# A change to a kernel

A Trainium2 kernel in raw Bass. Each change is traced through the code before it is run; then its result is given, and at the end why.

## The inputs

The reference program's inputs, by name, type and shape:

~~~text
x: float32 [4, 256, 256]
ctx_512: float32 [4, 256, 64]
L0_xattn_W0: float32 [8, 64, 32]
L0_xattn_a_self0: float32 [8, 32]
L0_xattn_a_neigh0: float32 [8, 32]
L0_xattn_b0: float32 [8, 32]
L0_xattn_W1: float32 [8, 256, 32]
L0_xattn_a_self1: float32 [8, 32]
L0_xattn_a_neigh1: float32 [8, 32]
L0_xattn_b1: float32 [8, 32]
L0_ffn_w_router: float32 [256, 8]
L0_ffn_w_gate: float32 [8, 256, 512]
L0_ffn_w_up: float32 [8, 256, 512]
L0_ffn_w_down: float32 [8, 512, 256]
L1_xattn_Wq: float32 [64, 64]
L1_xattn_Wk: float32 [64, 64]
L1_xattn_gamma_raw: float32 []
L1_ffn_ln1_w: float32 [256]
L1_ffn_ln2_w: float32 [256]
L1_ffn_Wq: float32 [256, 4096]
L1_ffn_Wk: float32 [256, 512]
L1_ffn_Wv: float32 [256, 512]
L1_ffn_Wo: float32 [4096, 256]
L1_ffn_Wr: float32 [256, 32]
L1_ffn_expert_bias: float32 [32]
L1_ffn_Wg: float32 [32, 256, 128]
L1_ffn_Wu: float32 [32, 256, 128]
L1_ffn_Wd: float32 [32, 128, 256]
L1_ffn_Wsg: float32 [256, 128]
L1_ffn_Wsu: float32 [256, 128]
L1_ffn_Wsd: float32 [128, 256]
~~~

## The kernel

This version passes the check below. Parts that the changes do not touch are left out, as marked.

~~~python
from contextlib import ExitStack
import numpy as np
import concourse.bass as bass
from concourse import mybir
P = 128
B, N, D = 4, 256, 256
T = B * N // P
NT = N // P
HC = D // P
FC = 64
GH, GO = 8, 32
E0, I0, K0 = 8, 512, 2
E1, I1, K1 = 32, 128, 8
TOPK = int(N * 0.3)
NH, KV, HD = 32, 4, 128
REP = NH // KV
EPS = 1e-5
# ... lines 18 to 23 left out
RING = 6
O_RING = 6
# ... lines 26 to 36 left out
X = mybir.AxisListType.X
def split_product(pe, out, lhs, rhs, first, last):
    pe.matmul(out, lhs[0], rhs[0], start=first, stop=False)
    pe.matmul(out, lhs[0], rhs[1], start=False, stop=False)
    return pe.matmul(out, lhs[1], rhs[0], start=False, stop=last)
def bcast(ap, where, count):
    return ap.unsqueeze(where).to_broadcast(
        list(ap.shape[:where]) + [count] + list(ap.shape[where:]))
class Chain:
    def __init__(self, eng, sem):
        self.eng, self.sem, self.n = eng, sem, 0
    def link(self, ins):
        self.n += 1
        ins.then_inc(self.sem, 1)
        self.eng.wait_ge(self.sem, self.n)
# ... lines 52 to 65 stand in the diff
          Wg, Wu, Wd, ident_in, ind_in, rope_q, rope_k, causal_in, before_in, out):
    with ExitStack() as ctx:
        def sb(name, shape, dt=F32):
            return ctx.enter_context(nc.sbuf_tensor(name, shape, dt))
        def sem(name):
            return ctx.enter_context(nc.semaphore(name))
        bank = [ctx.enter_context(nc.psum_tensor(f"bank{i}", [P, 512], F32)) for i in range(8)]
        xs = sb("xs", [P, T, D])
        actT = sb("actT", [P, HC, B * N])
        norm = sb("norm", [P, T, D])
        kv = sb("kv", [P, 2, B * N])
        ident = sb("ident", [P, P])
        stats = sb("stats", [P, T, 6])
        mv = sb("mv", [P, T, 2])
        sd = sb("sd", [P, T])
        rstd = sb("rstd", [P, T])
        mv3 = sb("mv3", [P, T, 2])
        sd3 = sb("sd3", [P, 2, T])
        rstd3 = sb("rstd3", [P, 2, T])
        blend = sb("blend", [P, 2, T])
        eps = sb("eps", [P, 2])
        sq = sb("sq", [P, D])
        lnw = sb("lnw", [P, 2, HC])
        rq = sb("rq", [P, 2, N])
        rk = sb("rk", [P, 2, N])
        causal = sb("causal", [P, 2 * P])
        wqk = sb("wqk", [FC, 2, FC])
        sim = sb("sim", [P, T, N])
        x3 = sim
# ... lines 95 to 97 left out
        route = sb("route", [P, 6, T, E1])
        rcol = sb("rcol", [P, 4, T])
        padded = sb("padded", [P, T, 16])
        kept = sb("kept", [P, T, 16])
        rtop = sb("rtop", [P, T, 8])
        wt1 = sb("wt1", [P, E1 + 1, T])
        wr0 = sb("wr0", [P, HC, E0])
        wr1 = sb("wr1", [P, HC, E1])
        eb = sb("eb", [P, E1])
# ... lines 107 to 115 left out
        early = ctx.enter_context(ExitStack())
        def sb_early(name, shape, dt=F32):
# ... lines 118 to 151 left out
        def sb_sparse(name, shape, dt=F32):
            return sparse.enter_context(nc.sbuf_tensor(name, shape, dt))
# ... lines 154 to 156 left out
        hid = sb_sparse("hid", [P, 2, I0])
        yg = sb_sparse("yg", [P, 3, D])
        sb_sparse("ahead", [P, 2 * HC * (REP + 1) * HD])
        before = sb_sparse("before", [P, P + TILES])
# ... lines 161 to 168 left out
        last = sb_sparse("last", [P, 2, T])
        slot = sb_sparse("slot", [P, K0, T], I32)
        w_tok = sb_sparse("w_tok", [P, K0, T])
# ... lines 172 to 191 stand in the diff
        gathered = ctx.enter_context(ExitStack())
        ytok = gathered.enter_context(nc.sbuf_tensor("ytok", [P, K0, T, D], F32))
        gathered.close()
        wo_r = sb("wo_r", [P, 2, 2, REP, D], F32R)
# ... lines 196 to 199 left out
        pmin = sb("pmin", [P, 4, 2])
        psum_ = sb("psum_", [P, 4, 2])
# ... lines 202 to 207 stand in the diff
        down_w = sb("down_w", [P, 2, I1 // P, D])
        x_rows = nc.dram_tensor("x_rows", (TILES * P, D), F32, kind="Internal").ap()
        y_rows = nc.dram_tensor("y_rows", (TILES * P, D), F32, kind="Internal").ap()
        S = {n: sem(n) for n in (
# ... lines 212 to 223 left out
            "adj_bias", "z_ready", "z_copied", "z_rest", "z_pool", "z_dve", "edge_done", "alpha_done", "alphaT_ready",
            "alphaT_act", "alphaT_dve", "av_done", "g_norm", "g_max", "g_exps", "g_elu",
# ... lines 226 to 232 stand in the diff
            "s_ready", "s_shift", "p_exp", "p_inv", "p_norm", "pT_ready", "pT_copied",
            "o_ready", "o_high", "o_copied", "o_used", "wo_added", "nought_set",
            "out_done")}
        expert_in = {1: (S["moe_in0"], S["moe_in1"])}
        mix = {
            1: dict(E=E1 + 1, IC=I1 // P, scale=1.0, wt=wt1, gu=S["gu1"], silu=S["silu1"],
                    hid=S["hid1"], down=S["down1"], acc=S["acc1"], whi=S["whi1"], wlo=S["wlo1"],
                    hidf=S["hidf1"], hidh=S["hidh1"], src=(Wg, Wu, Wd)),
# ... lines 241 to 261 left out
        Q_BANK, S_BANK, PT_BANK, O_BANK, W_BANK = bank[0:2], bank[2:4], bank[4], bank[5], bank[6:8]
        BLOCKS = 2 * KV
        BU = 2 * REP
        AU = BLOCKS * BU
        JOBS = REP + 2
# ... lines 267 to 272 stand in the diff
        def job_in(k, lag=0):
            n = next((n for n in range(BLOCKS * JOBS) if n // JOBS * BU + JOB_AT[n % JOBS] == k - lag), None)
            return None if n is None else (n, *divmod(n, JOBS))
# ... lines 276 to 388 left out
        def _(pe):
# ... lines 390 to 495 left out
            def turn_norm(which, w=None):
                for t in range(T + 2):
                    if t < T:
                        pe.wait_ge(S["norm_done"], which * T + t + 1)
                        if which * T + t >= 2:
                            pe.wait_ge(S["normT_copied"], which * T + t - 1)
                        for c in range(HC):
                            mm = pe.transpose(bank[t % 2][:, c * P:c * P + P], norm[:, t, c * P:c * P + P], ident[:])
                        mm.then_inc(S["normT_ready"], 1)
                    if w is not None and t >= 2:
                        E = w.shape[2]
                        pe.wait_ge(S["normT_copied"], which * T + t - 1)
                        for c in range(HC):
                            mm = pe.matmul(bank[2][:, (t - 2) * E:(t - 1) * E], actT[:, c, (t - 2) * P:(t - 1) * P],
# ... lines 510 to 554 stand in the diff
                pe.wait_ge(S["before_in"], 16)
                pe.wait_ge(S["chosen_done"], 1)
                pe.matmul(bank[3][:, 0:T * E0], before[:, 0:P], marks, start=True, stop=False)
# ... lines 558 to 562 left out
            def sparse_mixture():
                GB, UB, XB, HB, YB = bank[0:2], bank[2:4], bank[4], bank[5], bank[6:8]
# ... lines 565 to 596 left out
                def down(j):
                    pe.wait_ge(S["hgT_copied"], j + 1)
                    if j >= 2:
                        pe.wait_ge(S["y_copied"], j - 1)
                    for c in range(I0 // P):
                        mm = pe.matmul(YB[j % 2][:, 0:D], hgT[:, j % 2, c, :], flat_w[:, bass.ds(ats[j] + (2 * GU + c * D), D)],
                                       start=c == 0, stop=c == I0 // P - 1)
                    mm.then_inc(S["y_ready"], 1)
# ... lines 605 to 635 left out
            def attention():
# ... lines 637 to 689 left out
                def project_out(u):
                    blk, g, half, r, b2 = unit_of(u)
# ... lines 692 to 694 left out
                    if r == 0 and blk >= 1:
                        pe.wait_ge(S["wo_added"], 2 * (blk - 1) + b2 + 1)
                    if u < 2:
                        pe.wait_ge(S["normT_copied"], 2 * T)
# ... lines 699 to 707 left out
                for k in range(FIRST, END):
                    if 0 <= k - 2 < AU:
                        turn(k - 2)
                    if 0 <= k + 1 < AU:
# ... lines 712 to 717 stand in the diff
                        project_out(k - 5)
                    for t in {-1: (4, 5), 1: (6, 7)}.get(k, ()):
# ... lines 720 to 723 left out
            turn_norm(0, wr0)
            rank_slots()
            sparse_mixture()
            symmetric()
# ... lines 728 to 735 stand in the diff
            def roots(src, scale):
                act.activation(sd[:], src, ACT.Sqrt, bias=eps[:, 0:1], scale=scale).then_inc(S["sd_done"], 1)
            def graph_attention():
                FEAT, ZB, PTB = bank[0], bank[2:4], bank[4:6]
                def copy_z(k):
# ... lines 741 to 743 left out
                    act.activation(alpha[:, k % RING, :], ZB[k % 2][:], ACT.Copy, scale=NEG if k % 2 else 1.0).then_inc(S["z_copied"], 1)
                def copy_features(r):
                    act.wait_ge(S["feat_ready"], NT * (r + 1))
                    act.activation(feat[r % 2].rearrange("p u c -> p (u c)"), FEAT[:], ACT.Copy
                                   ).then_inc(S["feat_copied"], 1)
                def exps(k):
                    act.wait_ge(S["edge_done"], k + 1)
                    for nt in range(NT):
                        ins = act.activation(alpha[:, k % RING, nt * N:nt * N + N], alpha[:, k % RING, nt * N:nt * N + N],
# ... lines 753 to 769 left out
                for k in range(LAST):
# ... lines 771 to 776 left out
                    if (j := quad_at(k, 1)) is not None:
# ... lines 778 to 810 stand in the diff
                    act.wait_ge(S["xg_turned"], j + 1)
                    if j >= 2:
                        act.wait_ge(S["up_ready"], j - 1)
                    act.activation(xgT[:, j % 2].rearrange("p c n -> p (c n)"), XB[:, j % 2 * D:j % 2 * D + D], ACT.Copy
                                   ).then_inc(S["xgT_copied"], 1)
                def gates(j):
                    act.wait_ge(S["gate_ready"], j + 1)
                    if j >= 2:
                        act.wait_ge(S["hid_done"], j - 1)
                    act.activation(gact[:, j % 2, :], GB[j % 2][:], ACT.Silu, scale=0.5).then_inc(S["gact_done"], 1)
                def copy_hidden(j):
# ... lines 822 to 824 left out
                    act.activation(hgT[:, j % 2].rearrange("p c n -> p (c n)"), HB[:], ACT.Copy).then_inc(S["hgT_copied"], 1)
                def copy_out(j):
# ... lines 827 to 829 left out
                    act.activation(yg[:, j % 3, :], YB[j % 2][:, 0:D], ACT.Copy).then_inc(S["y_copied"], 1)
                copy_rows(0)
                for j in range(TILES + 1):
                    if j < TILES:
                        gates(j)
                    if j >= 1:
                        copy_hidden(j - 1)
                    if j + 1 < TILES:
# ... lines 838 to 848 stand in the diff
                    ins = act.activation(actT[:, c, t * P:t * P + P], src[:, c * P:c * P + P],
                                         ACT.Copy, scale=lnw[:, which - 1, c:c + 1])
                ins.then_inc(S["normT_copied"], 1)
            def roots_in(b):
                sl = slice(NT * b, NT * b + NT)
                act.wait_ge(S["tok_var"], b + 1)
                act.activation(sd[:, sl], mv[:, sl, 1], ACT.Sqrt, bias=eps[:, 0:1]).then_inc(S["tok_sd"], 1)
            def roots_out(b):
                sl = slice(NT * b, NT * b + NT)
# ... lines 858 to 868 left out
            def attention():
# ... lines 870 to 903 left out
                for k in range(FIRST, END):
# ... lines 905 to 920 left out
                    if k == -3:
# ... lines 922 to 927 stand in the diff
            for j in range(2):
                for half in range(2):
                    act.wait_ge(S["qk_ready"], 2 * j + half + 1)
                    act.activation(qkT[:, j, 512 * half:512 * half + 512], bank[2 * j + half][0:FC, :], ACT.Copy
                                   ).then_inc(S["qk_copied"], 1)
            for t in range(T):
                act.wait_ge(S["sim_ready"], t + 1)
                act.activation(sim[:, t, :], bank[4 + t % 4][:, 0:N], ACT.Copy).then_inc(S["sim_copied"], 1)
                act.wait_ge(S["sim_copied"], t + 1)
                act.activation(sig[:, t, :], sim[:, t, :], ACT.Sigmoid, scale=1.0 / 16).then_inc(S["sig_done"], 1)
# ... lines 938 to 942 left out
            act.wait_ge(S["rmax_done"], 1)
            act.activation(route[:, 0, :, 0:E0], route[:, 0, :, 0:E0], ACT.Exp).then_inc(S["rexp_done"], 1)
# ... lines 945 to 949 left out
            for b in range(2):
                roots_out(b)
                for t in range(NT * b, NT * b + NT):
# ... lines 953 to 969 stand in the diff
                both = adj[:, b].rearrange("p u n -> p (u n)")
                pool.tensor_scalar(both, both, 1.0, MASK, ALU.add, ALU.mult).then_inc(S["adj_bias"], 1)
            bias(0)
            for k in range(ALL):
                if k % 2:
# ... lines 975 to 977 left out
                    pool.tensor_scalar(rest[:], alpha[:, k % RING, :], 1.0 / NEG - 1.0, 0.0, ALU.mult, ALU.min
                                       ).then_inc(S["z_rest"], 1)
                    pool.wait_ge(S["z_rest"], k // 2 + 1)
                    pool.tensor_tensor(alpha[:, k % RING, :], alpha[:, k % RING, :], rest[:], ALU.add
# ... lines 982 to 1003 stand in the diff
                for t in range(T):
                    pool.indirect_dma_start(
                        out=x_rows, out_offset=bass.IndirectOffsetOnAxis(ap=slot[:, k, t:t + 1], axis=0),
                        in_=norm[:, t, :], in_offset=None).then_inc(S["rows_out"], 16)
            def low_weights(g, p):
                n = len(WQK_PARTS) * g + p + 1
                src = wk_g[:] if p == 0 else wq_g[:, :, 2 * HD * (p - 1):2 * HD * p]
# ... lines 1011 to 1016 stand in the diff
                                   wo_r[:, g % 2, 0, 2 * p:2 * p + 2].bitcast(F32), ALU.subtract).then_inc(S["wo_lo"], 1)
            def sines(n, blk, i):
# ... lines 1019 to 1025 left out
                pool.tensor_tensor(rot_s[:, m % 2].rearrange("p (b n) -> p b n", b=2),
                                   swap[:, m % 2].rearrange("p (b n) -> p b n", b=2),
                                   bcast(tab[:, 1, :], 1, 2), ALU.mult).then_inc(S["q_sin"], 1)
            for p in range(len(WQK_PARTS)):
                low_weights(0, p)
            for par in range(3):
                pool.wait_ge(S[f"y_out{par}"], 16 * len(range(par, TILES, 3)))
            for t in range(T):
                for k in range(K0):
                    pool.indirect_dma_start(
                        out=ytok[:, k, t, :], out_offset=None, in_=y_rows,
                        in_offset=bass.IndirectOffsetOnAxis(ap=slot[:, k, t:t + 1], axis=0)).then_inc(S[f"tok_in{t}"], 16)
            pool.wait_ge(S["att_in"], 48)
            for k in range(FIRST, END):
                if (q := job_in(k, 1)) is not None:
                    sines(*q)
                if (part := wqk_part_in(k)) is not None:
# ... lines 1043 to 1049 stand in the diff
            def statistics(src):
                for t in range(T):
                    dve.bn_stats(stats[:, t, :], src[:, t, :])
                chain.link(dve.engine_nop())
                for t in range(T):
                    ins = dve.bn_aggr(mv[:, t, :], stats[:, t, :])
                ins.then_inc(S["rstd_done"], 1)
            def inverses(n):
                dve.wait_ge(S["sd_done"], n + 1)
                chain.link(dve.reciprocal(rstd[:], sd[:]))
# ... lines 1060 to 1158 left out
            def router0():
# ... lines 1160 to 1163 left out
                dve.tensor_tensor(R(0), logits, bcast(rcol[:, 0, :], 2, E0), ALU.subtract).then_inc(S["rmax_done"], 1)
# ... lines 1165 to 1196 left out
                chain.link(dve.tensor_tensor(ends[:], bcast(before[:, P:P + TILES], 2, E0), bcast(end, 1, TILES), ALU.is_ge))
                chain.link(dve.tensor_reduce(owner[:], ends[:], X, ALU.add))
                dve.tensor_scalar(w_at[:], owner[:], float(E0 - 1), float(WROW), ALU.min, ALU.mult).then_inc(S["owner_done"], 1)
                for k, test in enumerate((ALU.is_equal, ALU.not_equal)):
# ... lines 1201 to 1223 stand in the diff
                    chain.link(dve.tensor_copy(work[:], sim[:, t, :]))
                chain.link(dve.max(top8[:], work[:]))
                if r < rounds:
                    chain.link(dve.match_replace(work[:], top8[:], work[:], -3.0e38))
                else:
                    dve.scalar_tensor_tensor(sig[:, t, :], sim[:, t, :], top8[:, TOPK % 8 - 1:TOPK % 8], sig[:, t, :],
                                             ALU.is_ge, ALU.mult).then_inc(S["sig_kept"], 1)
            def sparse_mixture():
                UB = bank[2:4]
                steps = TOPK // 8 + 1
                each = -(-T * steps // TILES)
                for j in range(TILES):
# ... lines 1236 to 1239 left out
                    dve.tensor_tensor(hid[:, j % 2, :], gact[:, j % 2, :], UB[j % 2][:], ALU.mult).then_inc(S["hid_done"], 1)
                    for n in range(each * j, min(each * j + each, T * steps)):
                        keep_top(*divmod(n, steps))
            def split_activations(n, half):
                cols = slice(512 * half, 512 * half + 512)
                dve.wait_ge(S["normT_copied"], n * T + (half + 1) * (T // 2))
                dve.tensor_copy(actT_r[:, 0, :, cols], actT[:, :, cols]).then_inc(S["actT_hi"], 1)
# ... lines 1247 to 1295 stand in the diff
                        ins = layer_norm_tile(norm[:, t, :], t, src)
                    else:
                        ins = dve.tensor_scalar(norm[:, t, :], xs[:, t, :], rstd[:, t:t + 1], None, ALU.mult)
                    ins.then_inc(S["norm_done"], 1)
                    if which == 0 and t >= 1:
                        copy_norm(which, t - 1)
                if which == 0:
                    copy_norm(which, T - 1)
            def copy_norm(which, t):
                dve.wait_ge(S["normT_ready"], which * T + t + 1)
                dve.tensor_copy(actT[:, :, t * P:t * P + P], bank[t % 2][:, 0:D].rearrange("p (c n) -> p c n", c=HC)
                                ).then_inc(S["normT_copied"], 1)
# ... lines 1308 to 1319 left out
            def gather(b):
                sl, ts = tiles_of(b)
# ... lines 1322 to 1372 left out
            def attention():
# ... lines 1374 to 1442 left out
                for k in range(FIRST, END):
# ... lines 1444 to 1466 left out
                        normalise_rows(3)
                    if k == 3:
# ... lines 1469 to 1474 stand in the diff
            dve.wait_ge(S["x_in"], 16)
            statistics(xs)
            inverses(0)
# ... lines 1478 to 1483 left out
            dve.wait_ge(S["sig_done"], T)
            sparse_mixture()
# ... lines 1486 to 1500 stand in the diff
    a = {k: np.asarray(v) for k, v in inputs.items()}
    flat = lambda name: a[name].reshape(-1)
    heads_last = lambda w: np.transpose(w, (1, 0, 2)).reshape(w.shape[1], -1)
# ... lines 1504 to 1511 left out
    before = np.zeros((P, P + TILES), np.float32)
# ... lines 1513 to 1544 left out
~~~

## The check

Each version is built for the chip and then run in the instruction-level simulator with its race detector on. The run must end, and the outputs must be finite and agree with the reference within bounds. A version can fail by a data race, a semaphore race, a deadlock, NaN or inf, wrong values, a read of memory that it has not written, or a refusal by the build. The simulator fills memory that was never written with NaN and refuses most reads of bytes that still belong to an earlier tile.

## Change 1, to the kernel above

~~~diff
--- before.py
+++ after.py
@@ -52,14 +52,16 @@
     def restart(self):
         self.eng.sem_clear(self.sem)
         self.n = 0
+EARLY = ((0, 0), (1, 0), (2, 0), (0, 1), (1, 1), (2, 1), (3, 0), (3, 1))
+AHEAD = 3
 def expert_steps(eng, steps, body):
-    body(0, 0)
-    body(1, 1)
-    turns = (steps - 3) // 4
+    for s in range(AHEAD, len(EARLY)):
+        body(s, s % 4)
+    turns = (steps - len(EARLY) - 1) // 4
     with eng.Fori(0, turns) as i:
         for m in range(4):
-            body(i * 4 + (2 + m), (2 + m) % 4)
-    for s in range(2 + 4 * turns, steps):
+            body(i * 4 + (len(EARLY) + m), m)
+    for s in range(len(EARLY) + 4 * turns, steps):
         body(s, s % 4)
 def build(nc, x, ctxT, W0, W1, a_self0, a_neigh0, a_self1, a_neigh1, b01,
           w_router, w_gate, w_up, w_down, WqT, WkT, gamma, ln1, ln2, Wq, Wk, Wv, Wo, Wr, ebias,
@@ -172,20 +174,24 @@
         sparse.close()
         actT_r = sb("actT_r", [P, 2, HC, B * N], F32R)
         parts = ctx.enter_context(ExitStack())
-        def sb_parts(name, shape):
-            return parts.enter_context(nc.sbuf_tensor(name, shape, F32R))
+        def sb_parts(name, shape, dt=F32R):
+            return parts.enter_context(nc.sbuf_tensor(name, shape, dt))
         gate_r = sb_parts("gate_r", [P, 2, 2, HC, I1])
         up_r = sb_parts("up_r", [P, 2, 2, HC, I1])
         down_r = sb_parts("down_r", [P, 2, 2, I1 // P, D])
         hidT = sb_parts("hidT", [P, 2, 2, I1 // P, 512])
+        gate_0 = sb_parts("gate_0", [P, 2, HC, I1])
+        up_0 = sb_parts("up_0", [P, 2, HC, I1])
+        down_0 = sb_parts("down_0", [P, 2, I1 // P, D])
+        silu = sb_parts("silu", [P, 2, 512], F32)
+        hidf = sb_parts("hidf", [P, 2, 512], F32)
         parts.close()
         wqk_r = sb("wqk_r", [P, 2, 2, HC, (REP + 1) * HD], F32R)
         swap = sb("swap", [P, 2, 512])
         resting = ctx.enter_context(ExitStack())
         def sb_resting(name, shape):
             return resting.enter_context(nc.sbuf_tensor(name, shape, F32))
-        silu = sb_resting("silu", [P, 2, 512])
-        hidf = sb_resting("hidf", [P, 2, 512])
+        sb_resting("below", [P, 2 * O_RING // 3, 512])
         norm_b = sb_resting("norm_b", [P, T // 2, D])
         resting.close()
         o_ring = sb("o_ring", [P, O_RING, 2, N], F32R)
@@ -202,6 +208,10 @@
         pinv = sb("pinv", [P, 4, 2])
         probT = sb("probT", [P, 2, 3 * P])
         nought = sb("nought", [P, 2 * D], BF16)
+        norm2 = sb("norm2", [P, T // 2, D])
+        ms = sb("ms", [P, T])
+        rms = sb("rms", [P, T])
+        minus_half = sb("minus_half", [P, NT])
         wo_g = sb("wo_g", [P, REP, D])
         gate_w = sb("gate_w", [P, 2, HC, I1])
         up_w = sb("up_w", [P, 2, HC, I1])
@@ -226,7 +236,7 @@
             "x1_ready", "x1_added",
             "rstd_done", "norm_done", "normT_ready", "normT_copied",
             "aT_ready", "aT_used", "tok_var", "tok_sd", "x3_var", "x3_sd",
-            "logit_ready", "rexp_done", "rmax_done",
+            "logit_ready", "rexp_done", "rmax_done", "sq_done", "ms_done", "rms_done", "norm2_done", "norm2T_ready",
             "gu1", "silu1", "hid1", "down1", "acc1", "whi1", "wlo1", "hidf1", "hidh1", "actT_hi", "actT_lo",
             "wqk_hi", "wqk_lo", "wo_hi", "wo_lo",
             "q_ready", "q_swapped", "q_taken", "q_sin", "q_rot",
@@ -267,6 +277,17 @@
         JOB_AT = (-7, -6, -4, -3, -1, 1, 2, 4, 5, 7)
         FIRST, END = JOB_AT[0], AU + 7
         WQK_PARTS = [slice(0, HD)] + [slice(HD + 2 * HD * p, 3 * HD + 2 * HD * p) for p in range(REP // 2)]
+        def placed(s, mod):
+            if isinstance(s, int) and s < len(EARLY):
+                e, half = EARLY[s]
+                if e in (0, 3):
+                    return half, (gate_0, up_0, down_0)
+                return half, tuple(w[:, e % 2] for w in (gate_r, up_r, down_r))
+            return mod % 2, tuple(w[:, mod // 2] for w in (gate_r, up_r, down_r))
+        def turn2_bank(t):
+            return (Q_BANK[0], Q_BANK[1], bank[1], bank[3])[t // 2][:, t % 2 * D:t % 2 * D + D]
+        def logit_bank(half):
+            return (Q_BANK[0] if half == 0 else bank[6])[:, 0:T // 2 * E1].rearrange("p (t e) -> p t e", t=T // 2)
         def unit_of(u):
             blk, rem = divmod(u, BU)
             return (blk, blk // 2, blk % 2) + divmod(rem, 2)
@@ -510,45 +531,79 @@
                                            w[:, c, :], start=c == 0, stop=c == HC - 1)
                 if w is not None:
                     mm.then_inc(S["logit_ready"], 1)
-            def mixture(which):
-                m = mix[which]
-                IC, steps = m["IC"], 2 * m["E"]
-                GB, UB, DB = bank[0:2], bank[2:4], bank[4:8]
-                def gate_up(s, mod):
-                    half, par = mod % 2, mod // 2
-                    if half == 0:
-                        pe.wait_ge(m["wlo"], 3 * (s // 2) + 3 if isinstance(s, int) else (s // 2) * 3 + 3)
-                    for ic in range(IC):
-                        q = s * IC + ic
-                        if not isinstance(s, int) or q >= 2:
-                            pe.wait_ge(m["hid"], q - 1)
-                        qp = (mod * IC + ic) % 2
-                        for dst, w in ((GB[qp], gate_r), (UB[qp], up_r)):
-                            for c in range(HC):
-                                mm = split_product(
-                                    pe, dst[:], [w[:, par, j, c, ic * P:ic * P + P] for j in range(2)],
-                                    [actT_r[:, j, c, half * 512:half * 512 + 512] for j in range(2)],
-                                    c == 0, c == HC - 1)
-                        mm.then_inc(m["gu"], 1)
-                def down(s, mod):
-                    pe.wait_ge(m["hid"], s * IC + IC)
-                    if not isinstance(s, int) or s >= 2:
-                        pe.wait_ge(m["acc"], s * 2 - 2)
-                    for j in range(4):
-                        for ic in range(IC):
-                            mm = split_product(
-                                pe, DB[2 * (mod % 2) + j // 2][:, j % 2 * D:j % 2 * D + D],
-                                [hidT[:, mod % 2, r, ic, j * P:j * P + P] for r in range(2)],
-                                [down_r[:, mod // 2, r, ic, :] for r in range(2)], ic == 0, ic == IC - 1)
-                        if j % 2 == 1:
-                            mm.then_inc(m["down"], 1)
+            GB, UB, DB = bank[0:2], bank[2:4], bank[4:8]
+            def gate_up(s, mod):
+                m = mix[1]
+                half, (gw, uw, dw) = placed(s, mod)
+                if isinstance(s, int) and s < 6:
+                    if s < AHEAD:
+                        pe.wait_ge(m["wlo"], 3 * s + 3)
+                    if s == 0:
+                        pe.wait_ge(S["actT_lo"], 3)
+                        pe.wait_ge(S["rexp_done"], 2)
+                    if s < 2:
+                        pe.wait_ge(S["s_shift"], AU - 1 + s)
+                    if s == AHEAD:
+                        pe.wait_ge(S["actT_lo"], 4)
+                elif half == 0:
+                    pe.wait_ge(m["wlo"], 3 * (s // 2) + 3 if isinstance(s, int) else (s // 2) * 3 + 3)
+                if not isinstance(s, int) or s >= 2:
+                    pe.wait_ge(m["hid"], s - 1)
+                for dst, w in ((GB[mod % 2], gw), (UB[mod % 2], uw)):
+                    for c in range(HC):
+                        mm = split_product(pe, dst[:], [w[:, j, c, :] for j in range(2)],
+                                           [actT_r[:, j, c, half * 512:half * 512 + 512] for j in range(2)],
+                                           c == 0, c == HC - 1)
+                mm.then_inc(m["gu"], 1)
+            def down(s, mod):
+                m = mix[1]
+                half, (gw, uw, dw) = placed(s, mod)
+                pe.wait_ge(m["hid"], s + 1)
+                if isinstance(s, int) and s == 1:
+                    pe.wait_ge(S["wo_added"], 2 * BLOCKS)
+                if isinstance(s, int) and s == 3:
+                    pe.wait_ge(S["rexp_done"], 3)
+                if not isinstance(s, int) or s >= 2:
+                    pe.wait_ge(m["acc"], s * 2 - 2)
+                for j in range(4):
+                    mm = split_product(
+                        pe, DB[2 * (mod % 2) + j // 2][:, j % 2 * D:j % 2 * D + D],
+                        [hidT[:, mod % 2, r, 0, j * P:j * P + P] for r in range(2)],
+                        [dw[:, r, 0, :] for r in range(2)], True, True)
+                    if j % 2 == 1:
+                        mm.then_inc(m["down"], 1)
+            def turn2(t):
+                pe.wait_ge(S["norm2_done"], t + 1)
+                if t < 4:
+                    pe.wait_ge(S["q_taken"], BLOCKS * JOBS - 1 + t // 2)
+                else:
+                    pe.wait_ge(mix[1]["hid"], 2)
+                for c in range(HC):
+                    mm = pe.transpose(turn2_bank(t)[:, c * P:c * P + P], norm2[:, t % 4, c * P:c * P + P], ident[:])
+                mm.then_inc(S["norm2T_ready"], 1)
+            def logits(half):
+                pe.wait_ge(S["normT_copied"], 2 * T + 4 * half + 4)
+                if half == 1:
+                    pe.wait_ge(mix[1]["acc"], 4)
+                for j in range(4):
+                    t = 4 * half + j
+                    for c in range(HC):
+                        mm = pe.matmul(logit_bank(half)[:, j, :], actT[:, c, t * P:t * P + P], wr1[:, c, :],
+                                       start=c == 0, stop=c == HC - 1)
+                mm.then_inc(S["logit_ready"], 1)
+            def mixture():
+                steps = 2 * mix[1]["E"]
                 def body(s, mod):
                     if not isinstance(s, int) or s + 1 < steps:
                         gate_up(s + 1, (mod + 1) % 4)
                     down(s, mod)
-                pe.wait_ge(S["rmax_done"], which + 1)
-                pe.wait_ge(S["actT_lo"], 4)
-                gate_up(0, 0)
+                down(0, 0)
+                down(1, 1)
+                for t in range(4, T):
+                    turn2(t)
+                gate_up(3, 3)
+                down(2, 2)
+                logits(1)
                 expert_steps(pe, steps, body)
             def rank_slots():
                 marks = chosen[:].rearrange("p t e -> p (t e)")
@@ -712,6 +767,14 @@
                         scores(k + 1)
                     if (q := job_in(k)) is not None:
                         project(*q)
+                    if k in (AU - 7, AU - 6):
+                        turn2(2 * (k - AU + 7))
+                        turn2(2 * (k - AU + 7) + 1)
+                    if k == AU - 4:
+                        logits(0)
+                    if k in (AU - 1, AU + 1, AU + 3):
+                        s = (k - AU + 1) // 2
+                        gate_up(s, s)
                     if 0 <= k - 3 < AU:
                         weigh(k - 3)
                     if 0 <= k - 5 < AU:
@@ -728,8 +791,7 @@
             for t in range(4):
                 turn_rows_norm(t)
             attention()
-            turn_norm(2, wr1)
-            mixture(1)
+            mixture()
         @block.scalar
         def _(act):
             chain = Chain(act, S["act_chain"])
@@ -778,33 +840,54 @@
                         exp_out(j)
                     if (r := starts_in(k, 1)) is not None:
                         copy_features(r)
-            def high_parts(which, e, par):
-                m = mix[which]
-                IC = m["IC"]
-                act.wait_ge(expert_in[which][par], e * 24 + (48 - 24 * par))
-                if not isinstance(e, int) or e >= 2:
+            def high_parts(e, par):
+                m = mix[1]
+                act.wait_ge(expert_in[1][par], e * 24 + (48 - 24 * par))
+                if isinstance(e, int) and e == 0:
+                    act.wait_ge(S["q_ready"], BLOCKS * JOBS)
+                if not isinstance(e, int) or e >= 3:
                     act.wait_ge(m["down"], e * 4 - 4)
-                I = IC * P
-                for w, r in ((gate_w[:, par, :, 0:I], gate_r[:, par, 0, :, 0:I]),
-                             (up_w[:, par, :, 0:I], up_r[:, par, 0, :, 0:I]),
-                             (down_w[:, par, 0:IC, :], down_r[:, par, 0, 0:IC, :])):
+                first = isinstance(e, int) and e in (0, 3)
+                for w, r in ((gate_w[:, par], gate_0[:, 0] if first else gate_r[:, par, 0]),
+                             (up_w[:, par], up_0[:, 0] if first else up_r[:, par, 0]),
+                             (down_w[:, par], down_0[:, 0] if first else down_r[:, par, 0])):
                     act.activation(r, w, ACT.Copy).then_inc(m["whi"], 1)
-            def mixture(which):
-                m = mix[which]
-                IC = m["IC"]
-                last = 2 * m["E"] - 2
+            def gates(s, mod):
+                m = mix[1]
+                act.wait_ge(m["gu"], s + 1)
+                if not isinstance(s, int) or s >= 2:
+                    act.wait_ge(m["hid"], s - 1)
+                act.activation(silu[:, mod % 2, :], bank[mod % 2][:], ACT.Silu, scale=m["scale"]).then_inc(m["silu"], 1)
+            def mixture():
+                last = 2 * mix[1]["E"] - 2
                 def body(s, mod):
-                    for ic in range(IC):
-                        q = s * IC + ic
-                        qp = (mod * IC + ic) % 2
-                        act.wait_ge(m["gu"], q + 1)
-                        if not isinstance(s, int) or q >= 2:
-                            act.wait_ge(m["hid"], q - 1)
-                        act.activation(silu[:, qp, :], bank[qp][:], ACT.Silu, scale=m["scale"]
-                                       ).then_inc(m["silu"], 1)
+                    gates(s, mod)
+                    if isinstance(s, int) and s == AHEAD:
+                        exps_of_logits(1)
                     if mod % 2 == 0 and (not isinstance(s, int) or s < last):
-                        high_parts(which, s // 2 + 1, (mod // 2 + 1) % 2)
-                expert_steps(act, 2 * m["E"], body)
+                        high_parts(s // 2 + 1, (mod // 2 + 1) % 2)
+                expert_steps(act, 2 * mix[1]["E"], body)
+            def squares(t):
+                act.wait_ge(S["wo_added"], 2 * (BLOCKS - 2) + t // 2 + 1)
+                if t >= 1:
+                    act.wait_ge(S["sq_done"], t)
+                act.activation(sq[:], xs[:, t, :], ACT.Square, scale=1.0 / 16, accum_out=ms[:, t:t + 1]
+                               ).then_inc(S["sq_done"], 1)
+            def scaled_rows(t):
+                act.wait_ge(S["rms_done"], t // 2 + 1)
+                if t >= 4:
+                    act.wait_ge(S["norm2T_ready"], t - 3)
+                act.activation(norm2[:, t % 4, :], xs[:, t, :], ACT.Copy, scale=rms[:, t:t + 1]).then_inc(S["norm2_done"], 1)
+            def copy_rows2(t):
+                act.wait_ge(S["norm2T_ready"], t + 1)
+                for c in range(HC):
+                    ins = act.activation(actT[:, c, t * P:t * P + P], turn2_bank(t)[:, c * P:c * P + P],
+                                         ACT.Copy, scale=lnw[:, 1, c:c + 1])
+                ins.then_inc(S["normT_copied"], 1)
+            def exps_of_logits(half):
+                act.wait_ge(S["logit_ready"], 2 + half)
+                act.activation(route[:, 0, 4 * half:4 * half + 4, :], logit_bank(half), ACT.Exp, scale=-1.0
+                               ).then_inc(S["rexp_done"], 1)
             def sparse_mixture():
                 GB, XB, HB, YB = bank[0:2], bank[4], bank[5], bank[6:8]
                 def copy_rows(j):
@@ -838,11 +921,6 @@
                         copy_rows(j + 1)
                     if j >= 1:
                         copy_out(j - 1)
-            def squares():
-                for t in range(T):
-                    act.wait_ge(S["wo_added"], 2 * (BLOCKS - 2) + t // 2 + 1)
-                    chain.link(act.activation(sq[:], xs[:, t, :], ACT.Square, accum_out=mv[:, t, 0:1]))
-                roots(mv[:, :, 0], 1.0 / D)
             def scaled_copy(which, t, src):
                 act.wait_ge(S["normT_ready"], which * T + t + 1)
                 for c in range(HC):
@@ -922,6 +1000,19 @@
                         roots_out(3)
                     for t in {0: (4, 5), 2: (6, 7)}.get(k, ()):
                         scaled_copy(1, t, turn_bank(t))
+                    if k in (AU, AU + 2, AU + 4):
+                        gates((k - AU) // 2, (k - AU) // 2)
+                    for t in {AU - 11: (0, 1), AU - 10: (2, 3), AU + 4: (4, 5), AU + 5: (6, 7)}.get(k, ()):
+                        squares(t)
+                    for t in {AU - 9: (0, 1), AU - 8: (2, 3), AU + 5: (4, 5), AU + 6: (6, 7)}.get(k, ()):
+                        scaled_rows(t)
+                    for t in {AU - 6: (0, 1), AU - 5: (2, 3), AU + 6: (4, 5, 6, 7)}.get(k, ()):
+                        copy_rows2(t)
+                    if k in (AU - 7, AU - 4, AU - 2):
+                        e = (AU - 7, AU - 4, AU - 2).index(k)
+                        high_parts(e, e % 2)
+                    if k == AU - 3:
+                        exps_of_logits(0)
             act.wait_ge(S["sim_in"], 64)
             act.wait_ge(S["zero_done"], 1)
             act.activation(gam[:, 1:2], gam[:, 0:1], ACT.Sigmoid).then_inc(S["gam_done"], 1)
@@ -953,17 +1044,11 @@
                     scaled_copy(1, t, turn_bank(t))
             roots_in(2)
             attention()
-            squares()
-            high_parts(1, 0, 0)
-            for t in range(T):
-                scaled_copy(2, t, bank[t % 2])
-            act.wait_ge(S["logit_ready"], 2)
-            act.activation(route[:, 0, :, :], bank[2][:, 0:T * E1].rearrange("p (t e) -> p t e", t=T),
-                           ACT.Sigmoid).then_inc(S["rexp_done"], 1)
-            mixture(1)
+            mixture()
         @block.gpsimd
         def _(pool):
             chain = Chain(pool, S["pool_chain"])
+            pool.memset(minus_half[:], -0.5)
             pool.memset(sq[:], 0.0).then_inc(S["row_zeroed"], 1)
             def bias(b):
                 pool.wait_ge(S["adj_ready"], b + 1)
@@ -982,22 +1067,24 @@
                                        ).then_inc(S["z_pool"], 1)
                 if (r := starts_in(k, 4)) is not None and r < B:
                     bias(r)
-            def low_parts(which):
-                m = mix[which]
-                I = m["IC"] * P
-                def expert(e, par):
-                    for j, (w, r) in enumerate(((gate_w[:, par, :, 0:I], gate_r[:, par, :, :, 0:I]),
-                                                (up_w[:, par, :, 0:I], up_r[:, par, :, :, 0:I]),
-                                                (down_w[:, par, 0:m["IC"], :], down_r[:, par, :, 0:m["IC"], :]))):
-                        pool.wait_ge(m["whi"], e * 3 + (j + 1))
-                        ins = pool.tensor_tensor(r[:, 1], w, r[:, 0].bitcast(F32), ALU.subtract)
-                        ins.then_inc(m["wlo"], 1)
-                pairs = m["E"] // 2
+            def low_parts(e, par=None):
+                m = mix[1]
+                first = isinstance(e, int) and e in (0, 3)
+                par = e % 2 if isinstance(e, int) else par
+                for j, (w, r) in enumerate(((gate_w[:, par], gate_0[:] if first else gate_r[:, par]),
+                                            (up_w[:, par], up_0[:] if first else up_r[:, par]),
+                                            (down_w[:, par], down_0[:] if first else down_r[:, par]))):
+                    pool.wait_ge(m["whi"], e * 3 + (j + 1))
+                    pool.tensor_tensor(r[:, 1], w, r[:, 0].bitcast(F32), ALU.subtract).then_inc(m["wlo"], 1)
+            def later_low_parts():
+                m = mix[1]
+                low_parts(3)
+                pairs = (m["E"] - 4) // 2
                 with pool.Fori(0, pairs) as i:
                     for par in range(2):
-                        expert(i * 2 + par, par)
-                for e in range(2 * pairs, m["E"]):
-                    expert(e, e % 2)
+                        low_parts(i * 2 + (4 + par), par)
+                for e in range(4 + 2 * pairs, m["E"]):
+                    low_parts(e)
             pool.wait_ge(S["zero_out"], 16 * TILES)
             pool.wait_ge(S["slot_done"], 1)
             for k in range(K0):
@@ -1011,6 +1098,12 @@
                 pool.wait_ge(S["wqk_hi"], n)
                 pool.tensor_tensor(wqk_r[:, g % 2, 1, :, WQK_PARTS[p]], src,
                                    wqk_r[:, g % 2, 0, :, WQK_PARTS[p]].bitcast(F32), ALU.subtract).then_inc(S["wqk_lo"], 1)
+            def inverse_rms(p):
+                sl = slice(2 * p, 2 * p + 2)
+                pool.wait_ge(S["sq_done"], 2 * p + 2)
+                pool.tensor_scalar(ms[:, sl], ms[:, sl], EPS, None, ALU.add).then_inc(S["ms_done"], 1)
+                pool.wait_ge(S["ms_done"], p + 1)
+                pool.tensor_tensor(rms[:, sl], ms[:, sl], minus_half[:], ALU.pow).then_inc(S["rms_done"], 1)
             def low_outputs(g, p):
                 pool.wait_ge(S["wo_hi"], REP // 2 * g + p + 1)
                 pool.tensor_tensor(wo_r[:, g % 2, 1, 2 * p:2 * p + 2], wo_g[:, 2 * p:2 * p + 2],
@@ -1043,7 +1136,11 @@
                     low_weights(*part)
                 if (part := wo_part_in(k)) is not None:
                     low_outputs(*part)
-            low_parts(1)
+                if k in (AU - 10, AU - 9, AU + 5, AU + 6):
+                    inverse_rms((AU - 10, AU - 9, AU + 5, AU + 6).index(k))
+                if k in (AU - 7, AU - 4, AU - 2):
+                    low_parts((AU - 7, AU - 4, AU - 2).index(k))
+            later_low_parts()
         @block.vector
         def _(dve):
             chain = Chain(dve, S["dve_chain"])
@@ -1201,23 +1298,31 @@
                     chain.link(dve.tensor_tensor(pick[:], rank, bcast(last[:, 0, :], 2, E0), test))
                     chain.link(dve.tensor_tensor(pick[:], pick[:], weight, ALU.mult))
                     chain.link(dve.tensor_reduce(w_tok[:, k, :], pick[:], X, ALU.add))
-            def router1():
-                dve.wait_ge(S["rexp_done"], 2)
-                chain.link(dve.tensor_tensor(route[:, 1], route[:, 0], bcast(eb[:], 1, T), ALU.add))
-                for t in range(T):
-                    dve.max(rtop[:, t, :], route[:, 1, t, :])
-                chain.link(dve.engine_nop())
-                for t in range(T):
-                    dve.match_replace(route[:, 2, t, :], rtop[:, t, :], route[:, 1, t, :], -3.0e38)
-                chain.link(dve.engine_nop())
-                chain.link(dve.tensor_tensor(route[:, 3], route[:, 2], route[:, 1], ALU.not_equal))
-                chain.link(dve.tensor_tensor(route[:, 4], route[:, 3], route[:, 0], ALU.mult))
-                chain.link(dve.tensor_reduce(rcol[:, 0, :], route[:, 4], X, ALU.add))
-                chain.link(dve.reciprocal(rcol[:, 1, :], rcol[:, 0, :]))
-                dve.memset(wt1[:, E1, :], 1.0)
-                chain.link(dve.tensor_tensor(wt1[:, 0:E1, :].rearrange("p e t -> p t e"), route[:, 4],
-                                             bcast(rcol[:, 1, :], 2, E1), ALU.mult))
-                chain.link(dve.engine_nop())
+            def router1(half, part):
+                ts = slice(4 * half, 4 * half + 4)
+                R = lambda j: route[:, j, ts, :]
+                if part == 0:
+                    dve.wait_ge(S["rexp_done"], 2 + half)
+                    chain.link(dve.tensor_scalar(R(0), R(0), 1.0, None, ALU.add))
+                    chain.link(dve.reciprocal(R(0), R(0)))
+                    chain.link(dve.tensor_tensor(R(1), R(0), bcast(eb[:], 1, T // 2), ALU.add))
+                    for t in range(4 * half, 4 * half + 4):
+                        ins = dve.max(rtop[:, t, :], route[:, 1, t, :])
+                    chain.link(ins)
+                    return
+                for t in range(4 * half, 4 * half + 4):
+                    ins = dve.match_replace(route[:, 2, t, :], rtop[:, t, :], route[:, 1, t, :], -3.0e38)
+                chain.link(ins)
+                chain.link(dve.tensor_tensor(R(3), R(2), R(1), ALU.not_equal))
+                chain.link(dve.tensor_tensor(R(4), R(3), R(0), ALU.mult))
+                chain.link(dve.tensor_reduce(rcol[:, 0, ts], R(4), X, ALU.add))
+                chain.link(dve.reciprocal(rcol[:, 1, ts], rcol[:, 0, ts]))
+                dve.memset(wt1[:, E1, ts], 1.0)
+                chain.link(dve.tensor_tensor(wt1[:, 0:E1, ts].rearrange("p e t -> p t e"), R(4),
+                                             bcast(rcol[:, 1, ts], 2, E1), ALU.mult))
+            def add_x3(t):
+                dve.wait_ge(S["norm2_done"], t + 1)
+                chain.link(dve.tensor_tensor(xs[:, t, :], xs[:, t, :], x3[:, t, :], ALU.add))
             def keep_top(t, r):
                 rounds = TOPK // 8
                 if r == 0:
@@ -1247,49 +1352,57 @@
                 dve.wait_ge(S["actT_hi"], 2 * (n - 1) + half + 1)
                 dve.tensor_tensor(actT_r[:, 1, :, cols], actT[:, :, cols], actT_r[:, 0, :, cols].bitcast(F32),
                                   ALU.subtract).then_inc(S["actT_lo"], 1)
-            def mixture(which):
-                m = mix[which]
-                IC, wt = m["IC"], m["wt"]
-                DB = bank[4:8]
-                def multiply(s, mod):
-                    if not isinstance(s, int) or s >= 2:
-                        dve.wait_ge(m["down"], s * 2 - 2)
-                    for ic in range(IC):
-                        qp = (mod * IC + ic) % 2
-                        dve.wait_ge(m["silu"], s * IC + (ic + 1))
-                        dve.tensor_tensor(hidf[:, qp, :], silu[:, qp, :], bank[2 + qp][:], ALU.mult
-                                          ).then_inc(m["hidf"], 1)
-                        dve.wait_ge(m["hidf"], s * IC + (ic + 1))
-                        dve.tensor_copy(hidT[:, mod % 2, 0, ic, :], hidf[:, qp, :]).then_inc(m["hidh"], 1)
-                        dve.wait_ge(m["hidh"], s * IC + (ic + 1))
-                        dve.tensor_tensor(hidT[:, mod % 2, 1, ic, :], hidf[:, qp, :],
-                                          hidT[:, mod % 2, 0, ic, :].bitcast(F32), ALU.subtract
-                                          ).then_inc(m["hid"], 1)
-                def add(s, mod):
-                    e = s // 2 if isinstance(s, int) else None
-                    for j in range(4):
-                        t = 4 * (mod % 2) + j
-                        if j % 2 == 0:
-                            dve.wait_ge(m["down"], s * 2 + (j // 2 + 1))
-                        if j == 0 and (e is None or s >= 2):
-                            dve.wait_ge(m["acc"], s * 2 - 2)
-                        if e is not None:
-                            w = wt[:, e, t:t + 1]
-                        else:
-                            w = wt[:, bass.ds((s - (mod % 2)) // 2, 1), t:t + 1].rearrange("p e t -> p (e t)")
-                        ins = dve.scalar_tensor_tensor(xs[:, t, :], DB[2 * (mod % 2) + j // 2][:, j % 2 * D:j % 2 * D + D],
-                                                       w, xs[:, t, :], ALU.mult, ALU.add)
-                        if j % 2 == 1:
-                            ins.then_inc(m["acc"], 1)
-                steps = 2 * m["E"]
-                multiply(0, 0)
-                if which == 1:
-                    chain.link(dve.tensor_tensor(xs[:], xs[:], x3[:], ALU.add))
+            DB = bank[4:8]
+            def multiply(s, mod):
+                m = mix[1]
+                qp = mod % 2
+                if not isinstance(s, int) or s >= 2:
+                    dve.wait_ge(m["down"], s * 2 - 2)
+                dve.wait_ge(m["silu"], s + 1)
+                dve.tensor_tensor(hidf[:, qp, :], silu[:, qp, :], bank[2 + qp][:], ALU.mult).then_inc(m["hidf"], 1)
+                dve.wait_ge(m["hidf"], s + 1)
+                dve.tensor_copy(hidT[:, qp, 0, 0, :], hidf[:, qp, :]).then_inc(m["hidh"], 1)
+                dve.wait_ge(m["hidh"], s + 1)
+                dve.tensor_tensor(hidT[:, qp, 1, 0, :], hidf[:, qp, :], hidT[:, qp, 0, 0, :].bitcast(F32), ALU.subtract
+                                  ).then_inc(m["hid"], 1)
+            def add(s, mod):
+                m, wt = mix[1], wt1
+                half = placed(s, mod)[0]
+                early = isinstance(s, int) and s < len(EARLY)
+                for j in range(4):
+                    t = 4 * half + j
+                    if j % 2 == 0:
+                        dve.wait_ge(m["down"], s * 2 + (j // 2 + 1))
+                    if j == 0 and not (isinstance(s, int) and s == 0):
+                        dve.wait_ge(m["acc"], 2 * s if early else s * 2 - 2)
+                    if isinstance(s, int):
+                        e = EARLY[s][0] if early else s // 2
+                        w = wt[:, e, t:t + 1]
+                    else:
+                        w = wt[:, bass.ds((s - (mod % 2)) // 2, 1), t:t + 1].rearrange("p e t -> p (e t)")
+                    ins = dve.scalar_tensor_tensor(xs[:, t, :], DB[2 * (mod % 2) + j // 2][:, j % 2 * D:j % 2 * D + D],
+                                                   w, xs[:, t, :], ALU.mult, ALU.add)
+                    if j % 2 == 1:
+                        ins.then_inc(m["acc"], 1)
+            def mixture():
+                steps = 2 * mix[1]["E"]
                 def body(s, mod):
                     if not isinstance(s, int) or s + 1 < steps:
                         multiply(s + 1, (mod + 1) % 4)
                     add(s, mod)
-                expert_steps(dve, steps, body)
+                multiply(2, 2)
+                split_activations(2, 1)
+                add(0, 0)
+                add(1, 1)
+                multiply(3, 3)
+                add(2, 2)
+                for t in range(4, T):
+                    add_x3(t)
+                multiply(4, 0)
+                router1(1, 0)
+                router1(1, 1)
+                add(3, 3)
+                expert_steps(dve, steps, lambda s, mod: None if isinstance(s, int) and s == AHEAD else body(s, mod))
             def normalised(which, subtract, src=xs):
                 for t in range(T):
                     if subtract:
@@ -1469,6 +1582,14 @@
                         split_activations(1, 1)
                     if 0 <= k - 6 < T:
                         residual(k - 6)
+                    if 0 <= k - (AU - 7) < 4:
+                        add_x3(k - (AU - 7))
+                    if k == AU - 4:
+                        split_activations(2, 0)
+                    if k in (AU - 2, AU - 1):
+                        router1(0, k - (AU - 2))
+                    if k in (AU + 1, AU + 3):
+                        multiply((k - AU - 1) // 2, (k - AU - 1) // 2)
             dve.memset(eps[:, 1:2], EPS * EPS)
             dve.memset(eps[:, 0:1], EPS).then_inc(S["zero_done"], 1)
             prepare_vectors()
@@ -1486,15 +1607,7 @@
             learned()
             into_attention()
             attention()
-            inverses(2)
-            dve.wait_ge(S["wo_added"], 2 * BLOCKS)
-            normalised(2, False)
-            split_activations(2, 0)
-            split_activations(2, 1)
-            dve.wait_ge(S["rexp_done"], 2)
-            dve.engine_nop().then_inc(S["rmax_done"], 1)
-            router1()
-            mixture(1)
+            mixture()
 def kernel(**inputs):
     import concourse.bacc as bacc
     from concourse.bass_utils import run_bass_kernel_spmd
~~~

### Trace

1. The diff, hunk by hunk.
- `EARLY`, `AHEAD` and `expert_steps` change the step order: steps 3 to 7 are unrolled, then loop, then tail.
- SBUF: `gate_0`, `up_0`, `down_0`, `silu` and `hidf` go into `parts`. `below` replaces the old pair in `resting`. `norm2`, `ms`, `rms` and `minus_half` are new after `nought`.
- Five semaphores, `placed`, `turn2_bank` and `logit_bank` are new.
- PE: `gate_up`, `down`, `turn2`, `logits` and `mixture`, with calls inside attention.
- Act: `high_parts`, `gates`, `squares`, `scaled_rows`, `copy_rows2` and `exps_of_logits`.
- Pool: a `minus_half` memset as first instruction, `low_parts`, `inverse_rms` and `later_low_parts`.
- DVE: `router1` in halves, `add_x3`, `multiply` and `add`. Old `squares`, `inverses(2)`, `normalised(2)` and the second increment of `rmax_done` are removed.

2. Loop numbers. `REP`=8, `BU`=16, `AU`=128, `JOBS`=10, `END`=135, E=33, steps=66. Unrolled steps are 3..7; turns=(66-9)//4=14, so the loop covers 8..63 and the tail 64, 65. Step 8 has mod 0. Each step comes once; DVE skips body(3) because `multiply(4, 0)` and `add(3, 3)` were issued by hand.

3. Weight slots. Expert 0 uses `gate_0`, expert 1 `gate_r[1]`, expert 2 `gate_r[0]`, expert 3 `gate_0`, expert 4 `gate_r[0]`. Does expert 3 overwrite expert 0 too soon? `act.wait_ge(m["down"], e * 4 - 4)` gives 8, so steps 0..3 have finished; step 3 is expert 0's last. Expert 4 waits for 12, after step 5, expert 2's last. Expert 5 waits for 16, and expert 1 ended at step 4. For the last expert, s=62 calls `high_parts(32, 0)`. Pool covers 3, then 4..31, then 32. The `wlo` wait before gate_up(6) is 12 and before gate_up(8) is 15. These counts agree.

4. Overlay of `parts`. Bytes: gate_r 4096, up_r 4096, down_r 4096, hidT 8192, three new tensors 6144, silu and hidf 8192, sum 34816. `wqk_r` is 36864, so `swap` is untouched. Is `wqk_r` still read by projection? The last job is at k=112+7=119, and expert 0 waits for `q_ready` at 80. `below` is 8192 and keeps `norm_b` at its old address.

5. PSUM. turn2(0,1) uses bank 0 after `q_taken` 79, and turn2(2,3) bank 1 after 80. logits(0) uses bank 0 after `normT_copied` 20. gate_up(0) writes banks 0 and 2 after `rexp_done` 2 and `s_shift` 127; gate_up(1) writes banks 1 and 3 after 128. turn2(4..7) uses banks 1 and 3 after `hid` 2. gate_up(3) waits for `actT_lo` 4, which follows `normT_copied` 24, so those banks have been read. logits(1) takes bank 6 after `acc` 4, and down(3) waits for `rexp_done` 3. down(1) waits for `wo_added` 16. The final reads of banks 4 and 5 are ordered in left-out lines of attention.

6. A cycle at the tail? Act at 132 runs gates(2) and squares(4,5), at 133 squares(6,7) and scaled_rows(4,5), at 134 scaled_rows(6,7) and copy_rows2(4..7). PE reaches turn2(4) after down(0) and down(1), which need `hid` 1 and 2, made by DVE at 129 and 131. DVE then waits for `silu` 3 and down 2, splits after 24, and adds 0 and 1. PE continues with gate_up(3), down(2) and logits(1); Act gives `silu` 4 and `rexp_done` 3. multiply(4) needs `silu` 5, which needs gate_up(5th) after `hid` 3. No wait looks back on a later one.

7. xs. Is it updated before Act reads it? `add_x3` waits `norm2_done` t+1, later than the square and the scaled copy. `add` waits acc 2*s in the early steps, so each sees all earlier sums. From step 8, acc 14 covers step 6, the last on that half. Weights for half 0 are linked at k=127, and half 1 before add(3).

8. RMS. The square with scale 1/16 sums to the mean over 256; eps is added, then pow. `sl` is two wide and `minus_half` is `[P, NT]` with NT=2. The Trainium skill does not say whether GpSimd takes pow.

9. Who keeps `minus_half` intact from the first Pool instruction to `inverse_rms(0)`? It is allocated after `sparse.close()`, and so may share addresses with tensors of an earlier phase. Its offset from the sparse base is at least actT_r 16384 + wqk_r 36864 + swap 4096 + o_ring 12288 + wo_r 32768 + probT 3072 + nought 1024 + norm2 4096 = 110592, plus lines 196 to 199. Above it stand wo_g 8192 and the expert buffers 6144, so with about 208 KiB (212992) usable, as the Trainium skill's SBUF page states, its address is at most about 198650.

10. How far up do sparse-phase tensors reach? The printed permanent tensors sum to about 57784. `flat_w[:, bass.ds(ats[j] + ...)]` with `w_at` = owner*WROW, owner up to 7, needs all eight experts resident: WROW is 2*1024+1024=3072 floats, so 98304 bytes. Before it may stand other tensors of an earlier phase, whose lines are left out. The permanent tensors and the experts already come to about 156088, without those. With those the figure may pass the bound on `minus_half`. The exact placement of flat_w is in left-out lines, so this is a guess, but the eight bytes likely lie inside memory that the sparse phase uses.

11. What orders the accesses then? `pool.memset(minus_half[:], -0.5)` carries no wait and no increment of its own, and weights are loaded by DMA from another queue. Nothing printed makes that load wait for the memset, nor the reverse; the early phase would likely have left the top of SBUF free for an immediate load. The two writes would then be unordered. Were they ordered, the exponent would hold a weight and `rms` would be wrong. The neighbouring long-lived constant `eps` lies in permanent space, which `minus_half` does not.

12. Weighing. The step schedule, slots, banks and tail waits close. The weak place is `minus_half`, written at kernel start in space shared with an earlier phase. The forecast is a data race between that memset and a load or write of the earlier phase; wrong values rank second, should that load be ordered. A pass remains possible if the left-out layout leaves those bytes free.

Verdict before the run: it fails with a data race (chance of passing: 42 in 100).

### Result

The version read memory that it had not written, or went out of bounds.

~~~text
RuntimeError: Attempt to read data for sbuf tensor minus_half (id: 112) accessed memory that's potentially conflicting with
  - w_all (line 120, 
~~~

## Trying a fix

Steps 9 and 10 found it: `minus_half` (id 112 in the message) shares bytes with the named tensor `w_all`, whose entry is cut after line 120. The memset precedes that phase. The constant must be written after it; `inverse_rms(0)`, beside `rms`, costs no permanent space.

~~~diff
--- before.py
+++ after.py
@@ -1049,5 +1049,4 @@
         def _(pool):
             chain = Chain(pool, S["pool_chain"])
-            pool.memset(minus_half[:], -0.5)
             pool.memset(sq[:], 0.0).then_inc(S["row_zeroed"], 1)
             def bias(b):
@@ -1102,4 +1101,6 @@
                 sl = slice(2 * p, 2 * p + 2)
                 pool.wait_ge(S["sq_done"], 2 * p + 2)
+                if p == 0:
+                    chain.link(pool.memset(minus_half[:], -0.5))
                 pool.tensor_scalar(ms[:, sl], ms[:, sl], EPS, None, ALU.add).then_inc(S["ms_done"], 1)
                 pool.wait_ge(S["ms_done"], p + 1)
~~~

At `inverse_rms(0)` the wait for `sq_done` 2 follows attention's output additions, so the sparse reads are over, and `chain.link` orders the memset before the pow. No address moves. The new link adds one count to `pool_chain`, which nothing printed contradicts. The remaining risk is a second fault hidden behind the first: the pow on Pool, the split router or the unrolled tail. Their counts closed in the trace, so a pass is more likely than not. Chance of passing: 70 in 100.

The patched version failed with a data race.

~~~text
PsumBankConflict: PSUM bank conflict (core 0): Activation READ(bank1) and the earlier PE WRITE(bank1) both use PSUM bank 1, partitions 0-31, and nothing orders them: the earlier instruction is PE instruction #3426 and engine Activation is only synchronized with PE instructions through #3424. Two engines may not access one 2048-byte PSUM bank within the same 32-partition quadrant at the same time, reads included and whether or not their bytes overlap (here partitions 0-127 on PE and 0-127 on Activation): the bank is one single-ported RAM per partition and the hardware does not arbitrate. On trn2 the NEFF runs to completion and NRT reports TRAINIUM_NC_ERROR_TYPE_PSUM_COLLISION (NRT_EXEC_COMPLETED_WITH_ERR, code 1004), a colliding read can return corrupted data and a colliding Activation or DVE write is mostly dropped; measured for every pairing of a PE write, an Activation read or write and a DVE read or write in one block, clean across quadrants and across banks. Order the two with a semaphore wait, or put them on different banks. (neuron-cc's scheduler fences such pairs, in a pass co
~~~

### A second try, on top of the first

The read of `minus_half` no longer fails; the first fault is gone and one that it hid shows. Activation reads bank 1 while PE #3426 writes it; Activation is ordered only through #3424. `turn2` issues two transposes a tile, and `turn2_bank` puts tiles 2, 3 and again 4, 5 in bank 1. `copy_rows2(t)` waits for `norm2T_ready` t + 1, so it may read tile t while PE writes tile t + 1. The gap of two fits. Which pair it was is not printed; likely 4 and 5. The end of the message is cut. The change set this off with the two-tile banks. The copy has to wait for both tiles. The same line serves banks 0 and 3, so all four pairs are covered there without moving a bank.

~~~diff
--- before.py
+++ after.py
@@ -880,5 +880,5 @@
                 act.activation(norm2[:, t % 4, :], xs[:, t, :], ACT.Copy, scale=rms[:, t:t + 1]).then_inc(S["norm2_done"], 1)
             def copy_rows2(t):
-                act.wait_ge(S["norm2T_ready"], t + 1)
+                act.wait_ge(S["norm2T_ready"], t // 2 * 2 + 2)
                 for c in range(HC):
                     ins = act.activation(actT[:, c, t * P:t * P + P], turn2_bank(t)[:, c * P:c * P + P],
~~~

The waits become 2, 2, 4, 4, 6, 6, 8, 8, so each pair's four transposes end before its first copy. No cycle arises: Activation issues `scaled_rows` for both tiles of a pair before either copy, and their waits, at most `norm2T_ready` 4, need only the first four tiles. `gate_up(3)` still waits through `actT_lo` 4. A third fault in the tail, or wrong values from the split router, remains possible. Chance of passing: 77 in 100.

The patched version passed the check.

The run confirms both patches together in the simulator; the first patch alone was run too and ended in the bank conflict, and the patched version was not run on a chip. Both cure their faults. The lines that declare and use `w_all` are left out, so that it is the buffer behind step 10's `flat_w` is likely but not shown. The pair wait gives up Activation copying an even tile while PE transposes the odd one, and the memset now stands on Pool's path to the first pow. Declaring `minus_half` beside `eps` would be another place to mend. That tiles 4 and 5 collided is a guess resting on left-out waits.

## Why change 1 failed

The rule that decides the first fault is the check's own: it refuses most reads of bytes that still belong to an earlier tile, this one among them. Before the change the root took its constant from `eps`, which is allocated ahead of the scoped stacks, so no other phase took its bytes.

The second fault falls under the Trainium skill's PSUM page: two engines may not use one bank and quadrant at once, whichever columns they touch. Before the change `scaled_copy(2, t, bank[t % 2])` read a bank that held one tile, so a wait for t + 1 was enough.

On a chip the exponent would be whatever `w_all` left there, so `rms` would be wrong (not run).

The trace in hindsight. Steps 9 and 10 found the place: `minus_half` is written at kernel start inside reused space. Step 11 then asked whether the two writes were ordered, saw that ordered writes would leave a weight in the exponent, and step 12 still put a race first. Neither asked what the check says at the read in `inverse_rms`. Here one write before the overlay and one read after it give a refusal even when the two writes are ordered.

Step 12's claim that the banks close is false. Step 5 named two tiles for each bank but left the wait for `norm2T_ready` in `copy_rows2` unexamined. The selection `[t // 2]` with `t % 2 * D` in `turn2_bank` puts both tiles of a pair in one bank, and `turn2` does not wait for the first tile's copy before it writes the second, so the copy needs a wait that covers both tiles.

Step 9's offset is only a lower bound, since lines 196 to 199 are not printed, and its upper bound is an estimate.

To carry over. When a change adds a constant set once at kernel start, check that no memory reused between that write and the last read covers it, or write it after that reuse; and where two tiles share a PSUM bank, check that each read by another engine is ordered against both writes, whether after them or before the second.
